# A change to a kernel

A Trainium2 kernel in raw Bass. Each change is traced through the code before it is run; then its result is given, and at the end why.

## The kernel

This version passes the check below. Parts that the changes do not touch are left out, as marked.

~~~python
from contextlib import ExitStack
import concourse.bass as bass
from concourse import mybir
F32 = mybir.dt.float32
BF16 = mybir.dt.bfloat16
ALU = mybir.AluOpType
ACT = mybir.ActivationFunctionType
AX_X = mybir.AxisListType.X
P = 128
HEADS = 16
HD = 16
TOPK = 16
# ... lines 13 to 20 left out
def build(nc, x, cond, ctx, w_ada, b_ada, w_qkv, b_qkv, w_so, b_so, w_q, b_q, w_kv, b_kv,
          w_co, b_co, w_m1, b_m1, w_m2, b_m2, out):
    B, L, C = x.shape
    LC = ctx.shape[1]
    HID = w_m2.shape[0]
    KC = C // P
# ... lines 27 to 29 left out
    U = B * HEADS
# ... lines 31 to 34 left out
    with ExitStack() as top:
# ... lines 36 to 39 left out
        def sbuf(stack, name, shape, dt=F32):
            return stack.enter_context(nc.sbuf_tensor(unique(name), shape, dt))
        def psum(stack, name, shape, dt=F32):
            return stack.enter_context(nc.psum_tensor(unique(name), shape, dt))
        fresh = []
        def sem(stack, name):
            fresh.append(stack.enter_context(nc.semaphore(unique(name))))
            return fresh[-1]
        def set_to_one(eng):
            for s in fresh:
                eng.sem_inc(s, 1)
            fresh.clear()
        def at(count):
            return count + 1
        s_held = top.enter_context(nc.semaphore("s_held"))
        qs_d = nc.dram_tensor("qs_d", [U * HD, COMBO, L], BF16)
        ks_d = nc.dram_tensor("ks_d", [U * HD, COMBO, L], BF16)
        vs_d = nc.dram_tensor("vs_d", [U, P, NT * HD], F32)
        qc_d = nc.dram_tensor("qc_d", [U * HD, COMBO, L], BF16)
        kc_d = nc.dram_tensor("kc_d", [U * HD, COMBO, LC], BF16)
        vc_d = nc.dram_tensor("vc_d", [U, P, NK * HD], F32)
        os_d = nc.dram_tensor("os_d", [2, U * HD, L], F32)
        oc_d = nc.dram_tensor("oc_d", [2, 2, U * HD, L], F32)
        xs = sbuf(top, "xs", [P, B, NT, C])
        ident = sbuf(top, "ident", [P, P])
        identb = sbuf(top, "identb", [P, P], BF16)
        negbig = sbuf(top, "negbig", [P, P], BF16)
        ones = sbuf(top, "ones", [P, P])
        modT = sbuf(top, "modT", [P, NMOD, B])
        gate = sbuf(top, "gate", [P, 3, B, C])
        mhalf = sbuf(top, "mhalf", [P, NT])
# ... lines 71 to 76 left out
        def load_context(sp, b, cs, s_c):
            cb = ctx[bass.ds(b, 1), :, :].rearrange("o r c -> (o r) c")
# ... lines 79 to 81 left out
        early = top.enter_context(ExitStack())
        wqkv = sbuf(early, "wqkv", [P, KC, 3 * C])
        wkv = sbuf(early, "wkv", [P, KC, 2 * C])
        bqk = sbuf(early, "bqk", [P, 2 * KC])
        bk = sbuf(early, "bk", [P, KC])
        bvs = sbuf(early, "bvs", [1, C])
        bvc = sbuf(early, "bvc", [1, C])
        cs = sbuf(early, "cs", [P, NK, C])
        s_we, s_c = (sem(early, n) for n in ("s_we", "s_c"))
        with ExitStack() as s:
# ... lines 92 to 99 left out
            s_x, s_w, s_sl, s_slb = (sem(s, n) for n in ("s_x", "s_w", "s_sl", "s_slb"))
            s_one, s_id, s_m, s_mc, s_g, s_gc = (sem(s, n) for n in
                                                 ("s_one", "s_id", "s_m", "s_mc", "s_g", "s_gc"))
            block = s.enter_context(nc.Block())
            @block.sync
            def _(sp):
# ... lines 106 to 120 left out
                sp.dma_start(bk[:, :], column(b_kv[0:C]), allow_slow_non_contiguous=True).then_inc(s_we, 16)
                sp.dma_start(bvc[:, :], row(b_kv[C:2 * C])).then_inc(s_we, 16)
                sp.dma_start(wqkv[:, :, :], w_qkv.rearrange("(k p) n -> p k n", p=P)).then_inc(s_we, 16)
                sp.dma_start(bqk[:, :], column(b_qkv[0:2 * C]), allow_slow_non_contiguous=True).then_inc(s_we, 16)
                sp.dma_start(bvs[:, :], row(b_qkv[2 * C:3 * C])).then_inc(s_we, 16)
# ... lines 126 to 142 left out
            def _(dve):
# ... lines 144 to 151 left out
                for b in range(B):
                    nc.vector.tensor_tensor(modT[:, :, b], psM[:, 0:NMOD, b], bac[:, :], ALU.add).then_inc(s_mc, 1)
                dve.wait_ge(s_mc, at(B))
                for part in (1, 4, 7):
                    m = modT[:, part * KC:(part + 1) * KC, :]
                    nc.vector.tensor_scalar(m, m, 1.0, None, ALU.add).then_inc(s_mc, 1)
                for n in range(3 * B):
                    dve.wait_ge(s_g, at(n + 1))
                    nc.vector.tensor_copy(gate[:, n // B, n % B, :], psG[n % 2][:, 0:C]).then_inc(s_gc, 1)
            @block.tensor
            def _(pe):
# ... lines 163 to 169 left out
                for n in range(3 * B):
                    g, b = n // B, n % B
                    cols = slice((3 * g + 2) * C, (3 * g + 3) * C)
                    if n >= 2:
                        pe.wait_ge(s_gc, at(n - 1))
                    nc.tensor.matmul(psG[n % 2][:, 0:C], ones[0:1, :], bar[:, cols], start=True, stop=False)
                    for k in range(KC):
                        mm = nc.tensor.matmul(psG[n % 2][:, 0:C], slb[:, k, b, :], wa[:, k, cols],
                                              start=False, stop=(k == KC - 1))
                    mm.then_inc(s_g, 1)
        def norm_buffers(s):
# ... lines 181 to 185 left out
            t["xn"] = sbuf(s, "xn", [P, NT, C])
            t["hT"] = sbuf(s, "hT", [P, KC, L])
            t["psX"] = [psum(s, f"psX{k}", [P, L]) for k in range(KC)]
            for n in ("stats", "aggr", "var", "rstd", "xnorm", "turned", "hready"):
                t[n] = sem(s, "s_" + n)
            return t
        def norm_vector(dve, t, b, added=None, n=None):
            for w in range(NT):
                if added is not None:
                    dve.wait_ge(added, at(n + w + 1))
                    dve.sem_inc(s_held, 1)
                nc.vector.bn_stats(t["st"][:, w, :], xs[:, b, w, :]).then_inc(t["stats"], 1)
            for w in range(NT):
                dve.wait_ge(t["stats"], at(NT * b + w + 1))
                dve.sem_inc(s_held, 1)
# ... lines 201 to 206 left out
        def norm_pool(pool, t, b):
            pool.wait_ge(t["aggr"], at(NT * (b + 1)))
            pool.wait_ge(t["xnorm"], at(NT * b))
            pool.sem_inc(s_held, 1)
            nc.gpsimd.tensor_scalar(t["ve"][:, :], t["mv"][:, :, 1], EPS, None, ALU.add).then_inc(t["var"], 1)
            pool.wait_ge(t["var"], at(b + 1))
            nc.gpsimd.tensor_tensor(t["rs"][:, :], t["ve"][:, :], mhalf[:, :], ALU.pow).then_inc(t["rstd"], 1)
# ... lines 214 to 220 left out
        def norm_scalar(act, t, b, which, used, uses):
            act.wait_ge(t["turned"], at(KC * NT * (b + 1)))
            act.wait_ge(used, at(uses * b))
            for k in range(KC):
                nc.scalar.activation(t["hT"][:, k, :], t["psX"][k][:, :], ACT.Identity,
                                     bias=modT[:, (3 * which) * KC + k, bass.ds(b, 1)],
                                     scale=modT[:, (3 * which + 1) * KC + k, bass.ds(b, 1)]).then_inc(t["hready"], 1)
        def split_buffers(s):
# ... lines 229 to 232 left out
            for n in ("prod", "biased", "part1", "rest", "part2", "part3"):
                t[n] = sem(s, "s_" + n)
            t["parted"] = [sem(s, f"s_parted{k}") for k in range(2)]
# ... lines 236 to 263 left out
        def split_sync(sp, t, b, J, j, n, dram, chunk, c0, up):
            sp.wait_ge(t["part3"], at(J * b + j + 1))
            sp.sem_inc(s_held, 1)
            for c, m in ((0, 3), (3, 2), (5, 1)):
                a = 0 if up else PARTS - m
                sp.dma_start(dram[bass.ds(b * C + chunk * P, P), c:c + m, c0:c0 + n],
                             t["Pt"][j % 2][:, a:a + m, 0:n]).then_inc(t["parted"][j % 2], 16)
        def add_buffers(s):
            t = {"psV": [psum(s, f"psV{k}", [P, 512]) for k in range(2)],
                 "tmp": [sbuf(s, f"tmp{k}", [P, C]) for k in range(2)]}
            for n in ("summed", "gated", "added"):
                t[n] = sem(s, "s_" + n)
            return t
        def add_tensor(pe, t, n, y, bias, lhs, rhs, chunks, first=False):
            if not first:
                pe.wait_ge(t["gated"], at(n - 1))
            ps = t["psV"][y][:, 0:C]
# ... lines 281 to 284 left out
        def add_vector(dve, t, n, y, b, w, which, first=False):
# ... lines 286 to 288 left out
            nc.vector.tensor_tensor(t["tmp"][y][:, :], t["psV"][y][:, 0:C],
                                    gate[:, which, bass.ds(b, 1), :], ALU.mult).then_inc(t["gated"], 1)
            dve.wait_ge(t["gated"], at(n + 1))
            xt = xs[:, b, w, :]
            nc.vector.tensor_tensor(xt, xt, t["tmp"][y][:, :], ALU.add).then_inc(t["added"], 1)
        def divide_buffers(s):
            t = {n: sbuf(s, n, [P, KC, L]) for n in ("oU", "oL", "oR", "oT")}
            for n in ("fetched", "inverted", "divided"):
                t[n] = sem(s, "s_" + n)
            return t
        def divide_sync(sp, t, b, dram):
            sp.wait_ge(t["divided"], at(b))
            for z, dst in enumerate((t["oU"], t["oL"])):
                sp.dma_start(dst[:, :, :], dram[z, bass.ds(b * C, C), :].rearrange("(k p) l -> p k l", p=P)
                             ).then_inc(t["fetched"], 16)
        def divide_vector(dve, t, b, k):
            if k == 0:
                dve.wait_ge(t["fetched"], at(32 * (b + 1)))
            nc.vector.reciprocal(t["oR"][:, k, :], t["oL"][:, k, :]).then_inc(t["inverted"], 1)
            if k == KC - 1:
                dve.wait_ge(t["inverted"], at(KC * (b + 1)))
                nc.vector.tensor_tensor(t["oT"][:, :, :], t["oU"][:, :, :], t["oR"][:, :, :], ALU.mult
                                        ).then_inc(t["divided"], 1)
        def head_major(ap):
            return ap.rearrange("p (h d) -> p h d", d=HD)
        with ExitStack() as s:
# ... lines 315 to 318 left out
            vhs = sbuf(s, "vhs", [P, HEADS, NT, HD])
            vhc = sbuf(s, "vhc", [P, HEADS, NK, HD])
            psX = t["psX"]
            psV = [psum(s, f"psV{k}", [P, 512]) for k in range(2)]
            s_bs, s_z, s_v, s_vc, s_vcd, s_vsd = (
                sem(s, n) for n in ("s_bs", "s_z", "s_v", "s_vc", "s_vcd", "s_vsd"))
            s_turned, s_ct = (sem(s, n) for n in ("s_cturned", "s_ct"))
# ... lines 326 to 335 left out
            block = s.enter_context(nc.Block())
            def batches(eng, body):
                with eng.Fori(0, B - 1) as b:
# ... lines 339 to 341 left out
            def _(sp):
                def body(b, more):
                    if more:
                        sp.wait_ge(s_turned, at(JC * (b + 1)))
                        sp.sem_inc(s_held, 1)
# ... lines 347 to 350 left out
                    sp.sem_inc(s_held, 1)
                    sp.dma_start(vc_d[bass.ds(b * HEADS, HEADS), :, :].rearrange("h p n -> p h n"),
                                 vhc[:, :, :, :].rearrange("p h w d -> p h (w d)")).then_inc(s_vcd, 16)
                    for j in range(JC, J):
                        split_sync(sp, f, b, J, j, L, qs_d if isq[j] else ks_d, j % KC, 0, isq[j])
                    sp.wait_ge(s_vc, at(NV * (b + 1)))
                    sp.sem_inc(s_held, 1)
                    sp.dma_start(vs_d[bass.ds(b * HEADS, HEADS), :, :].rearrange("h p n -> p h n"),
                                 vhs[:, :, :, :].rearrange("p h w d -> p h (w d)")).then_inc(s_vsd, 16)
                set_to_one(sp)
                batches(sp, body)
                for k in range(2):
                    sp.wait_ge(f["parted"][k], at(16 * PARTS * B * J // 2))
                sp.wait_ge(s_vcd, at(16 * B))
                sp.wait_ge(s_vsd, at(16 * B))
            @block.gpsimd
            def _(pool):
                nc.gpsimd.memset(vhc[KLAST // 32 * 32:P, :, NK - 1, :], 0.0).then_inc(s_z, 1)
                pool.wait_ge(s_z, at(1))
                with pool.Fori(0, B) as b:
                    norm_pool(pool, t, b)
                    for j in range(J):
                        split_pool(pool, f, b, J, j, width[j], isq[j])
            @block.vector
            def _(dve):
                def copies(b, start):
                    if not start:
                        dve.wait_ge(s_v, at(NV * (b - 1) + NK))
                    for g in range(NG):
                        for k in range(KC):
                            dve.wait_ge(s_turned, at(JC * b + KC * g + k + 1))
                            nc.vector.tensor_copy(cT[:, k, g * GT * P:g * GT * P + gw[g]],
                                                  psX[k][:, 0:gw[g]]).then_inc(s_ct, 1)
                def body(b, more):
# ... lines 385 to 390 left out
                        split_vector(dve, f, b, J, j, L, isq[j])
                dve.wait_ge(s_we, at(96))
                nc.vector.tensor_scalar(bqks[:, 0:KC], bqk[:, 0:KC], QSCALE, None, ALU.mult).then_inc(s_bs, 1)
                nc.vector.tensor_copy(bqks[:, KC:2 * KC], bqk[:, KC:2 * KC]).then_inc(s_bs, 1)
                copies(0, True)
                batches(dve, body)
            @block.scalar
            def _(act):
                act.wait_ge(s_we, at(96))
                act.wait_ge(s_bs, at(2))
                act.wait_ge(s_z, at(1))
                with act.Fori(0, B) as b:
                    for j in range(JC):
                        split_scalar(act, f, b, J, j, width[j], bk[:, j % KC:j % KC + 1], 1.0)
                        if j == 0:
                            act.wait_ge(s_vcd, at(16 * b))
                        for kt in beside(j):
                            act.wait_ge(s_v, at(NV * b + kt + 1))
                            nc.scalar.copy(vhc[0:rows[kt], :, kt, :],
                                           head_major(psV[kt % 2][0:rows[kt], 0:C])).then_inc(s_vc, 1)
                        if j == JC - 3:
                            norm_scalar(act, t, b, 0, s_v, NV)
                    for j in range(JC, J):
                        i = j - JC
                        split_scalar(act, f, b, J, j, L, bqks[:, i:i + 1], QSCALE if isq[j] else 1.0)
                        if j == JC:
                            act.wait_ge(s_vsd, at(16 * b))
                        for m in beside(j):
                            act.wait_ge(s_v, at(NV * b + m + 1))
                            nc.scalar.copy(vhs[:, :, m - NK, :], head_major(psV[m % 2][:, 0:C])).then_inc(s_vc, 1)
            @block.tensor
            def _(pe):
                def context_transposes(b, start):
                    pe.wait_ge(s_c, at(32 * (b + 1)))
                    if not start:
                        pe.wait_ge(t["hready"], at(KC * b))
                    for g in range(NG):
                        for k in range(KC):
                            pe.wait_ge(s_ct, at(JC * b if g == 0 else JC * b + KC * (g - 1) + k + 1))
                            for kt in range(g * GT, min(NK, (g + 1) * GT)):
# ... lines 431 to 434 left out
                def values(b, m, r, bias, lhs, rhs):
                    pe.wait_ge(s_vc, at(NV * b if m < 2 else NV * b + m - 1))
                    nc.tensor.matmul(psV[m % 2][0:r, 0:C], ones[0:1, 0:r], bias, start=True, stop=False)
                    for k in range(KC):
                        mm = nc.tensor.matmul(psV[m % 2][0:r, 0:C], lhs(k), rhs(k), start=False, stop=(k == KC - 1))
                    mm.then_inc(s_v, 1)
                def body(b, more):
                    for j in range(JC):
# ... lines 443 to 446 left out
                        for kt in beside(j):
                            values(b, kt, rows[kt], bvc[:, :], lambda k: cT[:, k, kt * P:kt * P + rows[kt]],
                                   lambda k: wkv[:, k, C:2 * C])
# ... lines 450 to 454 left out
                    for j in range(JC, J):
                        i = j - JC
                        split_tensor(pe, f, b, J, j, L, lambda k: wqkv[:, k, i * P:(i + 1) * P],
                                     lambda k: t["hT"][:, k, :])
                        w = i
                        values(b, NK + w, P, bvs[:, :], lambda k: t["hT"][:, k, w * P:(w + 1) * P],
                               lambda k: wqkv[:, k, 2 * C:3 * C])
                pe.wait_ge(s_we, at(96))
# ... lines 463 to 468 stand in the diff
                if n == 0:
                    pool.sem_inc(s_held, 1)
                    ins = nc.gpsimd.tensor_scalar(nm, m, -1.0, None, ALU.mult)
                elif n == 1:
                    pool.sem_inc(s_held, 1)
# ... lines 474 to 476 left out
                elif n == 3:
                    pool.sem_inc(s_held, 1)
# ... lines 479 to 490 left out
        with ExitStack() as s:
            G = 4
            NG = U // G
            LOADS = 3
            NS = 4
            Q = [sbuf(s, f"Q{k}", [P, G * L], BF16) for k in range(NS)]
            K = [sbuf(s, f"K{k}", [P, G * L], BF16) for k in range(NS)]
            V = [sbuf(s, f"V{k}", [P, G, NT * HD]) for k in range(NS)]
            VO = [sbuf(s, f"VO{k}", [P, G * NT, 4 * HD]) for k in range(NS)]
            W = sbuf(s, "W", [P, 2, L])
            OL = [sbuf(s, f"OL{y}", [4 * HD, L]) for y in range(2)]
            mx = [sbuf(s, f"mx{y}", [P, G * NT]) for y in range(2)]
            nm = sbuf(s, "nm", [P, G * NT])
            r1 = sbuf(s, "r1", [P, G * NT])
            mp = [sbuf(s, f"mp{y}", [P, G * NT, PARTS], BF16) for y in range(2)]
            psS = [psum(s, f"psS{y}", [P, L]) for y in range(2)]
            psT = psum(s, "psT", [P, G * L], BF16)
            psB = [psum(s, f"psB{y}", [P, L]) for y in range(2)]
            psO = [psum(s, f"psO{y}", [P, L]) for y in range(2)]
            s_ld = [sem(s, f"s_ld{k}") for k in range(NS)]
            s_st = [sem(s, f"s_st{r}") for r in range(G // 2)]
            (s_set, s_vo, s_sc, s_mx, s_chain, s_mt, s_qb, s_b, s_e, s_pv, s_ol) = (
                sem(s, n) for n in ("s_set", "s_vo", "s_sc", "s_mx", "s_chain", "s_mt", "s_qb", "s_b", "s_e",
                                    "s_pv", "s_ol"))
            block = s.enter_context(nc.Block())
            def groups(eng, body):
                with eng.Fori(0, NG // NS - 1) as i:
# ... lines 518 to 522 left out
            def _(sp):
                set_to_one(sp)
                def load(g, k):
                    rows = bass.ds(g * (G * HD), G * HD)
                    for dst, src in ((K[k], ks_d), (Q[k], qs_d)):
                        sp.dma_start(dst[0:KROWS, :].rearrange("r (u l) -> r u l", l=L),
                                     src[rows, :, :].rearrange("(u d) c l -> (d c) u l", d=HD)).then_inc(s_ld[k], 16)
                    sp.dma_start(V[k][:, :, :], vs_d[bass.ds(g * G, G), :, :].rearrange("u p n -> p u n")
                                 ).then_inc(s_ld[k], 16)
                def body(g, k, i, left):
                    for r in range(G // 2):
                        n = g * 2 + r
                        sp.wait_ge(s_ol, at(n + 1))
                        sp.sem_inc(s_held, 1)
                        for z in range(2):
                            sp.dma_start(os_d[z, bass.ds(n * 2 * HD, 2 * HD), :],
# ... lines 539 to 544 stand in the diff
                for r in range(G // 2):
                    sp.wait_ge(s_st[r], at(32 * NG))
            @block.gpsimd
            def _(pool):
                def front(g, k, i, left):
                    y = k % 2
                    pool.wait_ge(s_ld[k], at(16 * LOADS * (i + 1)))
                    pool.sem_inc(s_held, 1)
                    for r in range(2):
                        vo = VO[k][:, :, :].rearrange("p (u w) n -> p u w n", w=NT)[:, r:G:2, :, r * HD:(r + 1) * HD]
                        v = V[k][:, r:G:2, :].rearrange("p u (w d) -> p u w d", d=HD)
                        nc.gpsimd.tensor_copy(vo, v).then_inc(s_vo, 1)
                    pool.wait_ge(s_mx, at(G * (g + 1)))
# ... lines 558 to 562 left out
            def _(dve):
                beside_v = [(VO[k][:, :, :].rearrange("p (u w) n -> p u w n", w=NT)[:, r:G:2, :, :], 2 + r)
# ... lines 565 to 570 left out
                def front(g, y):
                    for j in range(G):
                        dve.wait_ge(s_sc, at(G * g + j + 1))
# ... lines 574 to 576 left out
                def body(g, k, i, left):
                    if left >= 2:
                        front(g + 2, k % 2)
                    if left:
                        maxima_into_q(g + 1, (k + 1) % NS)
                front(0, 0)
# ... lines 583 to 588 stand in the diff
                    for j in range(G):
                        n = g * G + j
                        act.wait_ge(s_pv, at(G * g if j < 2 else n - 1))
                        act.wait_ge(s_b, at(n + 1))
                        nc.scalar.activation(W[:, j % 2, :], psB[j % 2][:, :], ACT.Exp).then_inc(s_e, 1)
                        if j % 2:
                            r = j // 2
                            act.wait_ge(s_pv, at(n + 1))
                            act.wait_ge(s_st[r], at(32 * g))
# ... lines 598 to 600 left out
            def _(pe):
                def scores(g, i, y, j):
                    if j == 0:
                        pe.wait_ge(s_ld[y], at(16 * LOADS * (i + 1)))
                    pe.wait_ge(s_mx, at(G * g if j < 2 else G * g + j - 1))
# ... lines 606 to 610 left out
                def maxima(g, y):
                    pe.wait_ge(s_chain, at(5 * (g + 1)))
                    for w in range(G * NT):
                        tr = nc.tensor.transpose(psT[0:PARTS, w * P:(w + 1) * P], mp[y % 2][:, w, :], identb[:, :])
                    tr.then_inc(s_mt, 1)
                def shifted(g, y, j):
                    if j == 0:
                        pe.wait_ge(s_qb, at(g + 1))
                    n = g * G + j
                    pe.wait_ge(s_e, at(G * g if j < 2 else n - 1))
# ... lines 621 to 625 left out
                def product(g, y, j):
                    n = g * G + j
# ... lines 628 to 638 left out
                def body(g, k, i, left):
                    k2, i2 = (k + 2) % NS, i + (k + 2) // NS
                    for j in range(G):
                        shifted(g, k, j)
                        if left >= 2:
# ... lines 644 to 646 left out
                    if left:
                        maxima(g + 1, k + 1)
                    product(g, k, G - 1)
                pe.wait_ge(s_set, at(4 * NS))
                for g in range(2):
                    for j in range(G):
# ... lines 653 to 655 left out
        def cross_attention():
# ... lines 657 to 668 left out
            with ExitStack() as s:
# ... lines 670 to 696 left out
                s_ld = [sem(s, f"s_ld{k}") for k in range(NS)]
                s_st = [sem(s, f"s_st{y}") for y in range(2)]
                (s_set, s_vo, s_sc, s_ev, s_pick, s_own, s_runs, s_top, s_most, s_ok, s_redo, s_chain, s_mt, s_qb, s_b, s_e, s_pv,
                 s_ol) = (sem(s, n) for n in (
                     "s_set", "s_vo", "s_sc", "s_ev", "s_pick", "s_own", "s_runs", "s_top", "s_most", "s_ok", "s_redo", "s_chain", "s_mt",
                     "s_qb", "s_b", "s_e", "s_pv", "s_ol"))
                block = s.enter_context(nc.Block())
                def quarter(w):
                    return range(w * NK // NT, (w + 1) * NK // NT)
                def steps(eng, step):
                    with eng.Fori(0, U // NS - 1) as i:
# ... lines 708 to 714 left out
                def _(sp):
                    set_to_one(sp)
                    def load(u, k):
                        for dst, src in ((K[k], kc_d), (Q[k], qc_d)):
                            sp.dma_start(dst[0:KROWS, :],
                                         src[bass.ds(u * HD, HD), :, :].rearrange("d c l -> (d c) l")
                                         ).then_inc(s_ld[k], 16)
                        sp.dma_start(V[k][:, :, :], vc_d[bass.ds(u, 1), :, :].rearrange("o p n -> p (o n)")
                                     .rearrange("p (t d) -> p t d", d=HD)).then_inc(s_ld[k], 16)
                    def store(n, y):
                        sp.wait_ge(s_ol, at(n + 1))
                        sp.sem_inc(s_held, 1)
                        for r in range(2):
                            sp.dma_start(oc_d[:, :, bass.ds((2 * n + r) * HD, HD), :],
                                         OL[y][r * 4 * HD:(r + 1) * 4 * HD, :]).then_inc(s_st[y], 16)
                    def step(u, k, i, left):
                        sp.wait_ge(s_pv, at(NK * (u + 1)))
                        sp.sem_inc(s_held, 1)
                        if left == NS:
# ... lines 734 to 739 stand in the diff
                    sp.dma_start(bco[:, :], row(b_co)).then_inc(s_wl, 16)
                    sp.dma_start(bm2[:, :], row(b_m2)).then_inc(s_wl, 16)
                    sp.dma_start(bm1[:, :], column(b_m1), allow_slow_non_contiguous=True).then_inc(s_wl, 16)
                    sp.dma_start(wm1[:, :, :], w_m1.rearrange("(k p) n -> p k n", p=P)).then_inc(s_wl, 16)
                    sp.dma_start(wm2[:, :, :], w_m2.rearrange("(k p) n -> p k n", p=P)).then_inc(s_wl, 16)
                    steps(sp, step)
                    for y in range(2):
                        sp.wait_ge(s_st[y], at(32 * PAIRS // 2))
                @block.gpsimd
                def _(pool):
                    def marks(u, r, w):
                        pool.wait_ge(s_top, at(FT * (NT * u + w) + 3))
                        pool.sem_inc(s_held, 1)
                        nc.gpsimd.tensor_scalar(N[r][w][:, :], S[r][w][:, :], next8[r][:, w, 7:8], None,
                                                ALU.is_lt).then_inc(s_pick, 1)
                    def values(u, k, i):
                        pool.wait_ge(s_ld[k], at(16 * LOADS * (i + 1)))
                        pool.sem_inc(s_held, 1)
                        nc.gpsimd.tensor_copy(VO[k][:, :, 0:HD], V[k][:, :, :]
                                              ).then_inc(s_vo, 1)
                    def front(u, k):
# ... lines 761 to 764 left out
                        pool.sem_inc(s_held, 1)
                        nc.gpsimd.tensor_tensor(both[:, :], cnt[r][:, :, 0], cnt[r][:, :, 1], ALU.add
                                                ).then_inc(s_chain, 1)
                        pool.wait_ge(s_chain, at(8 * u + 1))
                        nc.gpsimd.tensor_tensor(half[:, :], both[:, 0:2], both[:, 2:4], ALU.add).then_inc(s_chain, 1)
                        pool.wait_ge(s_chain, at(8 * u + 2))
                        nc.gpsimd.tensor_tensor(mp[r][:, 0, 0:1], half[:, 0:1], half[:, 1:2], ALU.add
# ... lines 772 to 781 left out
                    with pool.Fori(0, U // NS - 1) as i:
                        for k in range(NS):
                            k2, i2 = after(k, i, 2)
                            values(NS * i + k + 2, k2, i2)
                            pool.wait_ge(s_b, at(NK * (NS * i + k + 1)))
                            pool.sem_inc(s_held, 1)
                            front(NS * i + k + 2, k2)
                    for k in range(NS - 2):
# ... lines 790 to 795 stand in the diff
                             [VO[k][:, :, HD:2 * HD] for k in range(NS)])
                    for k in range(NS):
                        nc.vector.memset(K[k][KROWS:KROWS + 1, :], 0.0).then_inc(s_set, 1)
                    for r in range(2):
                        for w in range(NT):
                            nc.vector.memset(S[r][w][:, LC - 1:LCE], LOWEST).then_inc(s_set, 1)
                    def runs(u, r, w, part, start):
                        n = NT * u + w
                        if part == 0:
                            if not start:
                                dve.wait_ge(s_top, at(FT * (n - NT + 1)))
                                dve.sem_inc(s_held, 1)
                            dve.wait_ge(s_ev, at(n + 1))
                            dve.sem_inc(s_held, 1)
# ... lines 810 to 813 left out
                    def choice(u, r, w, part):
# ... lines 815 to 817 left out
                        if part == 0:
                            dve.wait_ge(s_runs, at(n + 1))
                            dve.sem_inc(s_held, 1)
                            nc.vector.max(a, flat).then_inc(s_top, 1)
                        elif part == 1:
                            dve.wait_ge(s_top, at(FT * n + 1))
                            dve.sem_inc(s_held, 1)
                            nc.vector.match_replace(flat2, a, flat, LOWEST).then_inc(s_top, 1)
                        elif part == 2:
                            dve.wait_ge(s_top, at(FT * n + 2))
                            dve.sem_inc(s_held, 1)
                            nc.vector.max(b, flat2).then_inc(s_top, 1)
                        else:
                            dve.wait_ge(s_top, at(FT * n + 3))
                            dve.sem_inc(s_held, 1)
                            nc.vector.tensor_scalar(reach[:, :, :], cands[w][:, :, :], b[:, 7:8], 0.0, ALU.is_ge,
                                                    ALU.add, accum_out=cnt[r][:, w, 0:1]).then_inc(s_top, 1)
                            nc.vector.tensor_scalar(reach8[:, :], cands[w][:, :, 7], b[:, 7:8], 0.0, ALU.is_ge,
                                                    ALU.add, accum_out=cnt[r][:, w, 1:2]).then_inc(s_top, 1)
# ... lines 837 to 839 left out
                    def marks_anew(u, r):
                        for w in range(NT):
                            for n in range(RT):
                                if w or n:
                                    dve.wait_ge(s_redo, at(RT * (NT * u + w) + n))
                                    dve.sem_inc(s_held, 1)
# ... lines 846 to 857 left out
                    def check(u, k):
                        dve.wait_ge(s_most, at(u + 1))
                        dve.sem_inc(s_held, 1)
                        largest = dve.value_load(most[0:1, 0:1])
                        with dve.If(largest != TOPK * NT):
                            dve.wait_ge(s_pick, at(OWN * (u + 1)))
                            dve.wait_ge(s_own, at(u + 1))
                            dve.sem_inc(s_held, 1)
                            marks_anew(u, k % 2)
                        with dve.Else():
                            dve.sem_inc(s_redo, RT * NT)
                        dve.wait_ge(s_redo, at(RT * NT * (u + 1)))
                        dve.sem_inc(s_ok, 1)
                    def step(u, k, i, left):
                        r, r1 = k % 2, (k + 1) % 2
                        if not left:
# ... lines 874 to 887 left out
                            if w == 1:
                                count(u, k)
                    for w in range(NT):
                        for part in range(NT):
                            runs(0, 0, w, part, True)
# ... lines 893 to 898 stand in the diff
                        act.wait_ge(s_sc, at(NT * u + w + 1))
                        nc.scalar.copy(S[r][w][:, 0:LC], psS[:, 0:LC]).then_inc(s_ev, 1)
                    def exps(u, k, tiles):
                        for kt in tiles:
                            act.wait_ge(s_pv, at(NK * u if k == 0 and kt < NW else NK * u + kt - NW + 1))
# ... lines 904 to 909 left out
                    def step(u, k, i, left):
                        for w in range(NT):
                            exps(u, k, quarter(w))
                            if left >= 2:
# ... lines 914 to 917 left out
                            if w == 2 and left:
                                rows_into_q(u + 1, (k + 1) % NS)
                        if k % 2:
                            y = k // 2
                            act.wait_ge(s_pv, at(NK * (u + 1)))
                            act.wait_ge(s_st[y], at(32 * i))
# ... lines 924 to 931 left out
                def _(pe):
# ... lines 933 to 964 left out
                    def back(u, k, i, w, left):
                        k2, i2 = after(k, i, 2)
                        for kt in quarter(w):
                            shifted(u, k, kt)
                            if kt == quarter(w)[-1] and left >= 2:
# ... lines 970 to 977 left out
                    def step(u, k, i, left):
                        pe.wait_ge(s_ok, at(u + 1))
                        pe.wait_ge(s_pick, at(OWN * (u + 1)))
                        for w in range(NT):
                            back(u, k, i, w, left)
                            if w == 2 and left:
# ... lines 984 to 992 left out
        with ExitStack() as s:
            t = norm_buffers(s)
            f = split_buffers(s)
            a = add_buffers(s)
            wso = sbuf(s, "wso", [P, KC, C])
            bso = sbuf(s, "bso", [1, C])
# ... lines 999 to 1005 stand in the diff
            @block.sync
            def _(sp):
                set_to_one(sp)
                sp.dma_start(wso[:, :, :], w_so.rearrange("(k p) n -> p k n", p=P)).then_inc(s_w, 16)
# ... lines 1010 to 1017 stand in the diff
                        split_sync(sp, f, b, J, j, L, qc_d, j, 0, True)
                for b in range(B - 2, B):
                    for j in range(J):
                        split_sync(sp, f, b, J, j, L, qc_d, j, 0, True)
                for k in range(2):
                    sp.wait_ge(f["parted"][k], at(16 * PARTS * B * J // 2))
            @block.gpsimd
            def _(pool):
                norm_pool(pool, t, 0)
                with pool.Fori(0, B - 1) as b:
                    for j in range(J):
                        split_pool(pool, f, b, J, j, L, True)
                    norm_pool(pool, t, b + 1)
                for j in range(J):
                    split_pool(pool, f, B - 1, J, j, L, True)
            @block.vector
            def _(dve):
                dve.wait_ge(s_w, at(64))
                nc.vector.tensor_scalar(bqs[:, :], bq[:, :], QSCALE, None, ALU.mult).then_inc(s_bs, 1)
                def residual(b, start):
# ... lines 1038 to 1045 stand in the diff
                        divide_vector(dve, o, b + 1, k)
                    for j in range(J):
                        split_vector(dve, f, b, J, j, L, True)
                    residual(b + 1, False)
                for j in range(J):
                    split_vector(dve, f, B - 1, J, j, L, True)
            @block.scalar
            def _(act):
                act.wait_ge(s_bs, at(1))
                norm_scalar(act, t, 0, 1, f["prod"], J)
                with act.Fori(0, B - 1) as b:
                    for j in range(J):
                        split_scalar(act, f, b, J, j, L, bqs[:, j:j + 1], QSCALE)
                    norm_scalar(act, t, b + 1, 1, f["prod"], J)
                for j in range(J):
                    split_scalar(act, f, B - 1, J, j, L, bqs[:, j:j + 1], QSCALE)
            @block.tensor
            def _(pe):
                pe.wait_ge(s_w, at(64))
                def output(b, start):
                    pe.wait_ge(o["divided"], at(b + 1))
                    for w in range(NT):
                        add_tensor(pe, a, NT * b + w, w % 2, bso[:, :], lambda k: o["oT"][:, k, w * P:(w + 1) * P],
                                   lambda k: wso[:, k, :], KC, start and w < 2)
                def queries(b):
                    pe.wait_ge(t["hready"], at(KC * (b + 1)))
                    for j in range(J):
# ... lines 1073 to 1076 left out
                with pe.Fori(0, B - 1) as b:
                    queries(b)
                    output(b + 1, False)
                    norm_tensor(pe, t, b + 1)
                queries(B - 1)
        wco = sbuf(top, "wco", [P, KC, C])
        bco = sbuf(top, "bco", [1, C])
        wm1 = sbuf(top, "wm1", [P, KC, 2 * HID])
        bm1 = sbuf(top, "bm1", [P, 2 * HC])
# ... lines 1086 to 1098 stand in the diff
            psU = [psum(s, f"psU{k}", [P, L]) for k in range(2)]
            s_u, s_sa, s_gl, s_out = (sem(s, n) for n in ("s_u", "s_sa", "s_gl", "s_out"))
            H = HC // 2
            J = 2 * NT
            block = s.enter_context(nc.Block())
            @block.sync
            def _(sp):
                set_to_one(sp)
                def store(b, n):
                    sp.wait_ge(a["added"], at(n))
                    sp.sem_inc(s_held, 1)
                    ob = out[bass.ds(b, 1), :, :].rearrange("o l c -> (o l) c")
                    sp.dma_start(ob[SHIFT:L - SHIFT, :].rearrange("(t p) c -> p t c", p=P),
                                 xs[:, bass.ds(b, 1), 0:NT - 1, :].rearrange("p o t c -> p (o t) c")).then_inc(s_out, 16)
                    sp.dma_start(ob[L - SHIFT:L, :],
# ... lines 1114 to 1142 stand in the diff
                def residual(b, n, start):
                    for w in range(NT):
                        add_vector(dve, a, n + w, w % 2, b, w, 1, start and w < 2)
                    norm_vector(dve, t, b, a["added"], n)
                def glu(b, j):
                    n = HC * b + j
                    dve.wait_ge(s_sa, at(n + 1))
                    nc.vector.scalar_tensor_tensor(out=uT[:, j, :], in0=psU[j % 2][:, :],
                                                   scalar=bm1[:, HC + j:HC + j + 1], in1=SA[j % 2][:, :],
                                                   op0=ALU.add, op1=ALU.mult).then_inc(s_gl, 1)
# ... lines 1153 to 1159 stand in the diff
                        residual(b + 1, n, False)
                        n = n + NT
                    for j in range(H, HC):
                        glu(b, j)
# ... lines 1164 to 1171 stand in the diff
                body(B - 1, False)
            @block.scalar
            def _(act):
                def gates(b):
                    for j in range(HC):
                        n = HC * b + j
                        act.wait_ge(s_u, at(n + 1))
                        act.wait_ge(s_gl, at(HC * b if j < 2 else n - 1))
                        nc.scalar.activation(SA[j % 2][:, :], psA[j % 2][:, :], ACT.Silu, bias=bm1[:, j:j + 1]
                                             ).then_inc(s_sa, 1)
                act.wait_ge(s_wl, at(96))
                norm_scalar(act, t, 0, 2, s_u, HC)
                with act.Fori(0, B - 1) as b:
                    gates(b)
                    norm_scalar(act, t, b + 1, 2, s_u, HC)
                gates(B - 1)
# ... lines 1188 to 1194 stand in the diff
                def up(b, j):
                    pe.wait_ge(s_gl, at(HC * b if j < 2 else HC * b + j - 1))
                    for ps, c in ((psA, j * P), (psU, HID + j * P)):
                        for k in range(KC):
                            mm = nc.tensor.matmul(ps[j % 2][:, :], wm1[:, k, c:c + P], t["hT"][:, k, :],
                                                  start=(k == 0), stop=(k == KC - 1))
# ... lines 1201 to 1220 left out
                with pe.Fori(0, B - 1) as b:
# ... lines 1222 to 1242 left out
~~~

## The check

Each version is built for the chip and then run in the instruction-level simulator with its race detector on. The run must end, and the outputs must be finite and agree with the reference within bounds. A version can fail by a data race, a semaphore race, a deadlock, NaN or inf, wrong values, a read of memory that it has not written, or a refusal by the build. The simulator fills memory that was never written with NaN and refuses most reads of bytes that still belong to an earlier tile.

## Change 1, to the kernel above

~~~diff
--- before.py
+++ after.py
@@ -463,6 +463,7 @@
                 context_transposes(0, True)
                 batches(pe, body)
         early.close()
+        o = divide_buffers(top)
         def parts_of_minus(pool, s_chain, n0, m, nm, r1, mp):
             for n in range(5):
                 pool.wait_ge(s_chain, at(n0 + n))
@@ -539,6 +540,10 @@
                                          OL[r][z * 2 * HD:(z + 1) * 2 * HD, :]).then_inc(s_st[r], 16)
                     if left == NS:
                         load(g + NS, k)
+                    if left == NS - 1:
+                        for r in range(G // 2):
+                            sp.wait_ge(s_st[r], at(32 * (HEADS // G)))
+                        divide_sync(sp, o, 0, os_d)
                 for k in range(NS):
                     load(k, k)
                 groups(sp, body)
@@ -583,6 +588,8 @@
                 front(1, 1)
                 maxima_into_q(0, 0)
                 groups(dve, body)
+                for k in range(KC):
+                    divide_vector(dve, o, 0, k)
             @block.scalar
             def _(act):
                 def body(g, k, i, left):
@@ -734,6 +741,10 @@
                             load(u + NS, k)
                         if k % 2:
                             store(2 * i + k // 2, k // 2)
+                        if left == NS - 1:
+                            for y in range(2):
+                                sp.wait_ge(s_st[y], at(32 * (HEADS // NS)))
+                            fetch_both(sp, 0)
                     for k in range(NS):
                         load(k, k)
                     sp.dma_start(wco[:, :, :], w_co.rearrange("(k p) n -> p k n", p=P)).then_inc(s_wl, 16)
@@ -790,6 +801,7 @@
                         values(U - NS + k + 2, k + 2, U // NS - 1)
                         pool.wait_ge(s_b, at(NK * (U - NS + k + 1)))
                         front(U - NS + k + 2, k + 2)
+                    add_parts(pool, 0)
                 @block.vector
                 def _(dve):
                     set_ones(dve, s_set, K, [VO[k][:, :, :] for k in range(NS)],
@@ -893,6 +905,8 @@
                             if w:
                                 choice(0, 0, w - 1, part)
                     steps(dve, step)
+                    for k in range(KC):
+                        divide_vector(dve, o, B, k)
                 @block.scalar
                 def _(act):
                     def copy_scores(u, r, w):
@@ -999,7 +1013,6 @@
             wq = sbuf(s, "wq", [P, KC, C])
             bq = sbuf(s, "bq", [P, KC])
             bqs = sbuf(s, "bqs", [P, KC])
-            o = divide_buffers(s)
             s_w, s_bs = (sem(s, n) for n in ("s_w", "s_bs"))
             J = KC
             block = s.enter_context(nc.Block())
@@ -1010,8 +1023,7 @@
                 sp.dma_start(bso[:, :], row(b_so)).then_inc(s_w, 16)
                 sp.dma_start(wq[:, :, :], w_q.rearrange("(k p) n -> p k n", p=P)).then_inc(s_w, 16)
                 sp.dma_start(bq[:, :], column(b_q), allow_slow_non_contiguous=True).then_inc(s_w, 16)
-                for b in range(2):
-                    divide_sync(sp, o, b, os_d)
+                divide_sync(sp, o, 1, os_d)
                 with sp.Fori(0, B - 2) as b:
                     divide_sync(sp, o, b + 2, os_d)
                     for j in range(J):
@@ -1038,8 +1050,6 @@
                     for w in range(NT):
                         add_vector(dve, a, NT * b + w, w % 2, b, w, 0, start and w < 2)
                     norm_vector(dve, t, b, a["added"], NT * b)
-                for k in range(KC):
-                    divide_vector(dve, o, 0, k)
                 residual(0, True)
                 with dve.Fori(0, B - 1) as b:
                     for k in range(KC):
@@ -1086,13 +1096,25 @@
         wm2 = sbuf(top, "wm2", [P, HC, C])
         bm2 = sbuf(top, "bm2", [1, C])
         s_wl = sem(top, "s_wl")
+        odd = [sbuf(top, f"odd{z}", [P, KC, L]) for z in range(2)]
+        s_odd = sem(top, "s_odd")
+        def fetch_both(sp, b):
+            sp.wait_ge(o["divided"], at(B + b))
+            sp.sem_inc(s_held, 1)
+            for z in range(2):
+                for a, dst in enumerate(((o["oU"], o["oL"])[z], odd[z])):
+                    sp.dma_start(dst[:, :, :], oc_d[a, z, bass.ds(b * C, C), :]
+                                 .rearrange("(k p) l -> p k l", p=P)).then_inc(s_odd, 16)
+        def add_parts(pool, b):
+            pool.wait_ge(s_odd, at(16 * 4 * (b + 1)))
+            pool.sem_inc(s_held, 1)
+            for even, z in ((o["oU"], 0), (o["oL"], 1)):
+                nc.gpsimd.tensor_tensor(even[:, :, :], even[:, :, :], odd[z][:, :, :], ALU.add
+                                        ).then_inc(o["fetched"], 16)
         cross_attention()
         with ExitStack() as s:
             t = norm_buffers(s)
             a = add_buffers(s)
-            o = divide_buffers(s)
-            odd = [sbuf(s, f"odd{z}", [P, KC, L]) for z in range(2)]
-            s_odd = sem(s, "s_odd")
             SA = [sbuf(s, f"SA{k}", [P, L]) for k in range(2)]
             uT = sbuf(s, "uT", [P, HC, L])
             psA = [psum(s, f"psA{k}", [P, L]) for k in range(2)]
@@ -1114,29 +1136,18 @@
                                  xs[0:SHIFT, bass.ds(b, 1), NT - 1, :].rearrange("p o c -> p (o c)")).then_inc(s_out, 16)
                     sp.dma_start(ob[0:SHIFT, :],
                                  xs[SHIFT:P, bass.ds(b, 1), NT - 1, :].rearrange("p o c -> p (o c)")).then_inc(s_out, 16)
-                def fetch(b):
-                    sp.wait_ge(o["divided"], at(b))
-                    sp.sem_inc(s_held, 1)
-                    for z in range(2):
-                        for a, dst in enumerate(((o["oU"], o["oL"])[z], odd[z])):
-                            sp.dma_start(dst[:, :, :], oc_d[a, z, bass.ds(b * C, C), :]
-                                         .rearrange("(k p) l -> p k l", p=P)).then_inc(s_odd, 16)
-                for b in range(2):
-                    fetch(b)
+                fetch_both(sp, 1)
                 with sp.Fori(0, B - 2) as b:
-                    fetch(b + 2)
+                    fetch_both(sp, b + 2)
                     store(b, J * (b + 1) + NT)
                 store(B - 2, J * (B - 1) + NT)
                 store(B - 1, J * B)
                 sp.wait_ge(s_out, at(48 * B))
             @block.gpsimd
             def _(pool):
-                with pool.Fori(0, B) as b:
-                    pool.wait_ge(s_odd, at(16 * 4 * (b + 1)))
-                    pool.sem_inc(s_held, 1)
-                    for even, z in ((o["oU"], 0), (o["oL"], 1)):
-                        nc.gpsimd.tensor_tensor(even[:, :, :], even[:, :, :], odd[z][:, :, :], ALU.add
-                                                ).then_inc(o["fetched"], 16)
+                norm_pool(pool, t, 0)
+                with pool.Fori(1, B) as b:
+                    add_parts(pool, b)
                     norm_pool(pool, t, b)
             @block.vector
             def _(dve):
@@ -1153,7 +1164,7 @@
                 def body(b, more):
                     for j in range(H):
                         if more and j < KC:
-                            divide_vector(dve, o, b + 1, j)
+                            divide_vector(dve, o, B + b + 1, j)
                         glu(b, j)
                     n = J * b + NT
                     if more:
@@ -1164,8 +1175,6 @@
                     for w in range(NT):
                         add_vector(dve, a, n + w, w % 2, b, w, 2)
                 dve.wait_ge(s_wl, at(96))
-                for k in range(KC):
-                    divide_vector(dve, o, 0, k)
                 residual(0, 0, True)
                 with dve.Fori(0, B - 1) as b:
                     body(b, True)
@@ -1188,7 +1197,7 @@
             @block.tensor
             def _(pe):
                 def output(b, n, start):
-                    pe.wait_ge(o["divided"], at(b + 1))
+                    pe.wait_ge(o["divided"], at(B + b + 1))
                     for w in range(NT):
                         add_tensor(pe, a, n + w, w % 2, bco[:, :], lambda k: o["oT"][:, k, w * P:(w + 1) * P],
                                    lambda k: wco[:, k, :], KC, start and w < 2)
~~~

### Trace

1. The hunks in order:
   - After `early.close()`: `o = divide_buffers(top)` allocates oU, oL, oR, oT and semaphores fetched, inverted, divided for the rest of the kernel.
   - Self-attention sync: at `left == NS - 1`, waits on `s_st[r]`, then `divide_sync(sp, o, 0, os_d)`.
   - Self-attention vector: `divide_vector(dve, o, 0, k)` after `groups`.
   - Cross-attention sync: waits on `s_st[y]`, then `fetch_both(sp, 0)`.
   - Cross-attention gpsimd and vector: `add_parts(pool, 0)` and `divide_vector(dve, o, B, k)` at their ends.
   - Fourth block: its own `o`, its fetch of batch 0 and its division of batch 0 go.
   - Before `cross_attention()`: `odd`, `s_odd` and two helpers move to `top`.
   - Last block: fetches from batch 1, counts shifted by B, the pool loop split, division of batch 0 gone.

2. Names and initial values. `sem` appends to `fresh`, and each block's `set_to_one(sp)` adds 1 to whatever is there. The semaphores of `o` are created before the self-attention block, so its `set_to_one` raises them. `s_odd` is created before the call `cross_attention()`, so the cross block raises it. Can an increment reach `inverted` before the sync engine's increment? The reciprocal follows a wait on `fetched`, which needs DMAs issued after `set_to_one` on the same queue, so no. `fetch_both` and `add_parts` stand after the definition of `cross_attention` but before its call, and Python resolves them at the call.

3. First new fetch. Does `sp.wait_ge(s_st[r], at(32 * (HEADS // G)))` cover batch 0? G is 4, so the value is 129. A group stores, per r, two DMAs of 16 each: 32. Rows are `n * 2 * HD` with n = 2g + r, 32 rows each; batch 0 is rows 0 to 255, n = 0..7, groups 0..3. Four groups give 128, plus 1.

4. Could a later store fill that count? The Trainium skill's DMA page warns that two DMAs sharing one semaphore can meet a wait before the earlier one has landed. Here the scalar engine runs `act.wait_ge(s_st[r], at(32 * g))`, and the store of group g waits for `s_ol` at n + 1. The lines between them are left out, but the wait is where OL[r] becomes free for reuse. So group 4's stores on r follow full completion of groups 0..3, and 129 cannot include them. Both r are waited for.

5. Where this runs: `left == NS` is the case that loads g + NS, so `NS - 1` belongs to the first group without such a load, g = NG - 4 = 4B - 4; the lines of `groups` are left out. The fourth block's `Fori(0, B - 2)` and its batches 0 and 1 imply B of at least 2, so g is at least 4, and groups 0..3 were issued earlier on this queue. The wait ends. Later stores go to other rows of `os_d`, so DRAM is not shared with the read. `divided` at(0) = 1 is already there.

6. Vector side in self-attention: fetched goes 1 to 33; `at(32 * 1)` is 33, both DMAs whole. Two reciprocals take inverted to 3, and `at(KC)` with KC = 2 is 3 (C is 16 × 16 = 256). divided becomes 2. oU and oL are wholly written before they are read, although the bytes may have held weights. The sync engine does not depend on this vector tail, so no cycle forms.

7. Fourth block, by hand. `divide_sync(sp, o, 1, os_d)` waits divided 2: met, so oU and oL are free. Trip b = 0 fetches batch 2 after divided 3, which comes from `divide_vector(b + 1)`. That call waits fetched 65 = 1 + 32·2: batches 0 and 1. The last trip b = B - 3 fetches B - 1 after divided B. At the end fetched is 32B + 1, inverted 2B + 1, divided B + 1. `output(0)` waits divided 2: met, and oT was filled in the previous block. Does removing the division before `residual(0, True)` drop a needed wait? Its waits concerned only fetched and inverted; the residual has its own.

8. Cross fetch. `store(2 * i + k // 2, k // 2)` runs at odd k, 32 per y per i. With y in 0..1, NS is 4, and i = 0..3 covers units 0..15, batch 0: 128 + 1, as waited for. `act.wait_ge(s_st[y], at(32 * i))` precedes the reuse of OL[y], as in step 4. The point is u = U - 4, after stores for i up to 4B - 2, at least 6. `fetch_both(sp, 0)` waits divided at(B) = B + 1: met at block start. oU and oL are no longer read by anybody, and `odd` is new. Later stores write other rows.

9. Does pool or vector deadlock? Four DMAs bring s_odd to 65, what `add_parts(pool, 0)` asks. Its two adds raise fetched by 32 to 32(B + 1) + 1, the vector's value. Both adds are on one engine and both must complete to reach it. They stand after all the pool's `front` calls, and the vector's division after all its steps, so nothing upstream waits on them. The operands are SBUF, legal for GpSimd. After this, inverted is 2(B + 1) + 1 and divided B + 2.

10. Are DMA and pool increments of `fetched` mixed at one wait? The DMA increments ended in the fourth block, where the vector waited for all 32B, and blocks separate them. Every later increment comes from the pool.

11. Last block. `fetch_both(sp, 1)` waits divided B + 2: met, and the earlier readers of `odd` finished before it. Pool: `norm_pool(pool, t, 0)`, then b = 1 with s_odd at 129 and fetched to 32(B + 2) + 1. The vector in trip b = 0 divides with index B + 1: fetched 32(B + 2) + 1, agreeing. The last division has index 2B - 1, with fetched 64B + 1 and s_odd at 64B + 1. `output(b)` waits divided B + b + 2: batch 0 is index B, giving B + 2. Trip b = 0 of the fetch waits at(B + 2) = B + 3, after the division of batch 1. In every formula on the semaphores of `o` the batch index is shifted by exactly B.

12. Could oT of batch b + 1 be overwritten while the tensor engine still reads batch b? The vector reaches body b only after `residual` of b, whose `add_vector` consumes the PSUM results of those matmuls; its opening wait lines are left out, but the changed lines alter only the count base. The norm order on the pool, 0 then 1, keeps `aggr` and `xnorm` waits in sequence.

13. Space. psX [P, L] and the DMA shapes suggest L = 512, making `o` 16 KiB and `odd` 8 KiB per partition. Self-attention grows by 16 KiB, cross-attention by 24; the others do not grow. Sizes depending on B, LC and HID are not printed, so the total cannot be formed. No PSUM is added.

14. Weighing: counts, lifetimes and orders agree at each trip traced. The riskiest new access is the read of `os_d` while later groups still store; `sp.wait_ge(s_st[r], at(32 * (HEADS // G)))` closes it, with its twin on `s_st[y]` for `oc_d`. The residual risk is space in cross-attention. The forecast is a pass.

Verdict before the run: it passes the check (chance of passing: 84 in 100).

### Result

The version failed with a semaphore race.

~~~text
SemaphoreRace: DVE (I-8965) waits for semaphore $209 s_summed_2 >= 2, which can be met by PE (I-9392) (incremented it to 1), PE (I-9395) (incremented it to 2) and also by PE (I-9392) (incremented it to 1), SP (I-8820) (incremented it to 3): on hardware the wait may pass after either.
~~~

## Trying a fix

The DVE wait for s_summed_2 >= 2 is likely the first add of the last block. It needs SP's `set_to_one` increment and PE (I-9392). PE (I-9395) also counts: with `start and w < 2` PE skips `gated`, so both PE increments can reach 2 before SP (I-8820). Formerly `output(0)` needed a division fed by DMAs issued after `set_to_one`. Now `pe.wait_ge(o["divided"], at(B + b + 1))` is already met by cross-attention, and `s_wl` is older too. A repair must put PE after the whole `set_to_one`. `s_out` is the last semaphore created, and its DMAs follow PE's work, so a PE wait for 1 orders PE, then DVE through `summed`, then the pool through `aggr`. The fourth block is safe through its new `s_w`.

~~~diff
--- before.py
+++ after.py
@@ -1197,4 +1197,5 @@
             @block.tensor
             def _(pe):
+                pe.wait_ge(s_out, at(0))
                 def output(b, n, start):
                     pe.wait_ge(o["divided"], at(B + b + 1))
~~~

PE cannot raise `summed` before SP has raised every fresh semaphore of the last block, so the second PE increment is ordered after both counted ones. Only SP's increment can meet the new wait: the stores on `s_out` need `added`, which follows PE. SP waits for nothing before `set_to_one`, so no cycle forms. No space is added. What remains is a later fault hidden by this one, likely in left-out lines of the final block; a pass is favoured. Chance of passing: 88 in 100.

The patched version passed the check.

The run confirms that `pe.wait_ge(s_out, at(0))` removes the reported race and exposes no other; it tests no hunk alone, and the patched version was not run on a chip. The patch cures the fault: SP's increment of `s_out` follows its others, so PE starts behind all of `set_to_one`. Every hunk of the change stays, and only PE work ahead of that raise is given up. The try's "must" is too strong: for the reported wait it is enough that PE's second increment of `summed` comes after SP's, or after the wait. The route to the pool through `aggr`, and PE's wait on `s_wl` in the last block, are guesses at left-out lines.

## Why change 1 failed

The rule that the check applies: an increment that a wait for at least a count did not count, and that could stand in for one that it counted, is safe only if it is ordered after the wait, or after all the increments that were counted. Before the change the last block made its own `o`, so `divided` could reach the 2 that PE waited for only through `fetch` DMAs issued after `set_to_one(sp)`. With the change nothing orders PE's second increment of `summed` after SP's, nor after the DVE's wait.

By the code's arithmetic a late +1 leaves the count lower, never higher: both ways to 2 include the first PE sum. Only the checker objects, provided increments are atomic.

The trace in hindsight. Step 11 went wrong. It checked "`output(b)` waits divided B + b + 2: batch 0 is index B, giving B + 2" as a number and noted that every formula on `o` shifts by B. It did not ask whether that wait, now met at block start, had been the one putting PE behind `set_to_one` in the last block.

Step 2 raised the right question, "Can an increment reach `inverted` before the sync engine's increment?", but only for `inverted`. It never put it to `summed`, created in the last block by `a = add_buffers(s)`. Step 7 asked what the removed division protected in the fourth block; no step asked it for the last block. Step 12's claim that the changed lines alter "only the count base" is false for the same reason, though its answer about oT stands. Step 14's "counts, lifetimes and orders agree at each trip traced" is false of the orders, and it left space as the only residual risk.

The printed code pointed to it: `set_to_one(sp)` opens the last block, and the printed wait of PE's first sums there, on `divided`, was already met in an earlier block. The other lines that open PE's work there are left out. The counts in steps 3 to 10 hold on recount, and the patched version keeps them.

To carry over. When a semaphore moves out of a block that starts by raising its fresh semaphores from one engine, check for each wait whether an increment by another engine could stand in for that raise, and whether it is still ordered after the raise and the other counted increments, or after the wait; a wait already met at block entry does not order an engine behind the raise.
